# A change to a kernel

A Trainium2 kernel in raw Bass. Each change is traced through the code before it is run; then its result is given, and at the end why.

## The inputs

From the reference program:

~~~python
kernel_name = 'mk_gps_d1_gnn_r8_93bc4c'
~~~

The reference program's inputs, by name, type and shape:

~~~text
x: float32 [6250, 256]
src: int32 [106250]
dst: int32 [106250]
edge_weight: float32 [106250]
edge_weight_n2: float32 [106250]
L0_gnn_weight_low: float32 [256, 256]
L0_gnn_weight_high: float32 [256, 256]
L0_gnn_weight_mlp: float32 [256, 256]
L0_gnn_att_vec_low: float32 [256, 1]
L0_gnn_att_vec_high: float32 [256, 1]
L0_gnn_att_vec_mlp: float32 [256, 1]
L0_gnn_att_vec: float32 [3, 3]
L0_mix_w_qkv: float32 [256, 768]
L0_mix_b_qkv: float32 [768]
L0_mix_kln_g: float32 [32]
L0_mix_kln_b: float32 [32]
L0_mix_vln_g: float32 [32]
L0_mix_vln_b: float32 [32]
L0_mix_w1: float32 [256, 256]
L0_mix_b1: float32 [256]
L0_mix_w2: float32 [256, 256]
L0_mix_b2: float32 [256]
L0_ffn_attention_mask: float32 [8, 1, 1, 512]
L0_ffn_wr: float32 [256, 1]
L0_ffn_br: float32 [1]
L0_ffn_w1: float32 [256, 1024]
L0_ffn_b1: float32 [1024]
L0_ffn_w2: float32 [1024, 256]
L0_ffn_b2: float32 [256]
~~~

## The kernel

This version passes the check below. Parts that the changes do not touch are left out, as marked.

~~~python
from contextlib import ExitStack
import concourse.bass as bass
from concourse import mybir
F32 = mybir.dt.float32
F16 = mybir.dt.float16
I32 = mybir.dt.int32
U16 = mybir.dt.uint16
BF16 = mybir.dt.bfloat16
ALU = mybir.AluOpType
ACT = mybir.ActivationFunctionType
# ... lines 11 to 17 stand in the diff
GS = 10
# ... lines 19 to 26 stand in the diff
    return bass.ds(start, size)
def wait(eng, sem, value):
    if isinstance(value, int) and value <= 0:
        return
    eng.wait_ge(sem, value)
def build(nc, a, out):
    N, D = a["x"].shape
    E = a["src"].shape[0]
    HID = a["L0_ffn_w1"].shape[1]
    T = -(-N // P)
    TAIL = N - (T - 1) * P
    NB = 2 * T
    KD = D // P
    KF = HID // P
    HEADS, HC = 8, 32
    G = -(-E // (P * BB))
# ... lines 43 to 46 left out
    UNITS = GC // 2
    STEPS = PR * UNITS
    CAP = 2 * STEPS
    CHUNKS = G * STEPS
# ... lines 51 to 58 stand in the diff
    EARLY = 3
    Q = T // 2
    NW = 27
    FOUR = 4
    NQ = -(-T // FOUR)
# ... lines 64 to 70 stand in the diff
        sems = {}
        def S(name):
            if name not in sems:
                sems[name] = ctx.enter_context(nc.semaphore(name))
            return sems[name]
# ... lines 76 to 78 left out
        arena_a = sb("arena", [P, AW])
        def place_at(at, shape, dt=F32):
            n = 1
            for m in shape[1:]:
                n *= m
            width = n if dt in (F32, I32) else -(-n // 2)
            assert at + width <= AW, (at, shape)
            flat = arena_a[0:shape[0], at:at + width]
            if dt != F32:
                flat = flat.bitcast(dt)
            if len(shape) == 2:
                return flat
            names = "abcd"[:len(shape) - 1]
            return flat.rearrange(f"p ({' '.join(names)}) -> p {' '.join(names)}", **dict(zip(names, shape[1:])))
        class Region:
            def __init__(self, at):
                self.at = at
            def take(self, shape, dt=F32):
                t = place_at(self.at, shape, dt)
                n = 1
                for m in shape[1:]:
                    n *= m
                self.at += n if dt in (F32, I32) else -(-n // 2)
                return t
        base = sb("base", [P, T * D])
        side = sb("side", [P, T * D])
# ... lines 105 to 107 left out
        MIXED = r1.at
# ... lines 109 to 119 left out
        SORTED = r1.at
        oh = r1.take([P, BB, NB], BF16)
        prod = r1.take([P, BB, NB + GS], F16)
# ... lines 123 to 126 left out
        diag = r1.take([P, NB])
        rankf = r1.take([P, GROUPS * NB], F16)
        stage_rec = r1.take([P, 2, GC * 4])
        iota_q = r1.take([P, STEPS], U16)
        r2 = Region(MIXED)
        w1f = r2.take([P, KD, HID])
        w2f = r2.take([P, KF, D])
        wlow = r2.take([P, KD, D])
        whigh = r2.take([P, KD, D])
        att_rows = r2.take([P, 2, D])
# ... lines 137 to 144 stand in the diff
        cand = r2.take([P, 15])
        cnt = r2.take([P, 15])
        thr = r2.take([P, 2, 5])
# ... lines 148 to 159 stand in the diff
        def lead_take(where, shape, dt=F32):
            n = 1
            for m in shape[1:]:
                n *= m
            width = n if dt in (F32, I32) else -(-n // 2)
            at = lead[where]
            lead[where] = at + width
            assert lead[where] <= T * D
            flat = (base if where == "base" else side)[0:shape[0], at:at + width]
            if dt != F32:
                flat = flat.bitcast(dt)
            if len(shape) == 2:
                return flat
            names = "abcd"[:len(shape) - 1]
            return flat.rearrange(f"p ({' '.join(names)}) -> p {' '.join(names)}", **dict(zip(names, shape[1:])))
        digit = lead_take("base", [P, 3, SLOTS], I32)
        h12 = lead_take("base", [P, 2, SLOTS], BF16)
        oh2 = lead_take("base", [P, SLOTS * H2], BF16)
        oh1 = lead_take("side", [P, SLOTS * H1], BF16)
        grid = lead_take("base", [P, H1, HG], I32)
        grid_eq = lead_take("base", [P, H1, HG])
        jmask = lead_take("base", [P, HG])
        hmask = lead_take("base", [P, H1])
        spread = lead_take("base", [P, H2, H1, H2])
        hsel = lead_take("base", [P, G * H2, HG])
        hcnt = lead_take("base", [P, G, H2])
        cnt_i = lead_take("base", [P, G], I32)
        cnt_b = lead_take("base", [P, G], I32)
# ... lines 188 to 196 left out
        ddi = lead_take("base", [P, G], I32)
        dlo = lead_take("base", [P, G], I32)
        pclip = lead_take("side", [1, NR])
        pint = lead_take("side", [1, NR], I32)
        ptab = lead_take("side", [1, NR], I32)
        pparts = lead_take("side", [1, 3, T], I32)
        halfdiff = lead_take("side", [P, P])
        wqkv = lead_take("side", [P, KD, 3 * D])
        bqkv = lead_take("side", [P, 3 * D])
        wkv = lead_take("side", [P, KD, 2 * D])
        wq = lead_take("side", [P, KD, D])
        bkv = lead_take("side", [P, 2 * D])
        bkv3 = lead_take("side", [P, 2 * D], BF16)
        row32 = lead_take("side", [P, P], I32)
# ... lines 211 to 220 left out
        before = sb("before", [P, P], BF16)
# ... lines 222 to 239 left out
        packed = sb("packed", [1, T], I32)
# ... lines 241 to 265 left out
        here_nodes = sb("here_nodes", [P, 2, BK])
        sg = sb("sg", [P, 8, 3])
        nr = sb("nr", [P, 8])
        nri = sb("nri", [P, 2], I32)
# ... lines 270 to 276 left out
        bank = [ctx.enter_context(nc.psum_tensor(f"bank{i}", [P, 512], F32)) for i in range(8)]
        psT = bank[2].rearrange("p (k u n) -> p k u n", k=KD, u=2)
        KVB = (3, 4, 6, 7)
        RANKS = GROUPS * NB
        DEST = 320
        block = ctx.enter_context(nc.Block())
        def schedule(eng, slot):
            for n in range(2):
                slot(n, n, n, n + 1, n - 1, None, None)
            with eng.Fori(1, 5) as it:
                for par in range(2):
                    n = 2 * it + par
                    slot(n, par, n, n + 1, n - 1, None, None)
            for n in range(10, MIX + 2):
                slot(n, n % 2, n if n < NQ else None, n + 1 if n + 1 < NQ else None, n - 1 if n - 1 < NQ else None,
                     n - MIX if n >= MIX else None, n - MIX - 1 if n > MIX else None)
            with eng.Fori(8, 12) as it:
                for par in range(2):
                    n = 2 * it + par
                    slot(n, par, None, None, None, n - MIX, n - MIX - 1)
            for n in range(24, G):
                slot(n, n % 2, None, None, None, n - MIX if n - MIX < NQ else None, n - MIX - 1)
        def tiles_of(a):
# ... lines 300 to 319 stand in the diff
            stage(2, True, True, True, False)
            with eng.Fori(3, T) as i:
                stage(i, True, True, True, True)
# ... lines 323 to 327 left out
        def quad_rows(dram, a):
            v = dram[ds(a * FOUR * P, FOUR * P), :] if not isinstance(a, int) else dram[a * FOUR * P:(a + 1) * FOUR * P, :]
# ... lines 330 to 334 left out
        def _(sp):
            sp.wait_ge(S("raw_padded"), 3)
            for k, name in ((0, "src"), (3, "dst"), (1, "edge_weight"), (2, "edge_weight_n2")):
                v = a[name]
                dst = raw[:, k, :].bitcast(I32) if k in (0, 3) else raw[:, k, :]
                sem = S("src_loaded") if k == 0 else S("raw_loaded")
                with nc.allow_non_contiguous_dma(reason="the few edges beyond whole columns"):
# ... lines 342 to 344 left out
            sp.dma_start(bqkv[:, :], a["L0_mix_b_qkv"].rearrange("(o n) -> o n", o=1).to_broadcast([P, 3 * D])).then_inc(S("qkv_loaded"), 16)
            def load_x(a, par):
                wait(sp, S("xn_ready"), a - 1)
                sp.sem_inc(S("sp_tick"), 1)
# ... lines 349 to 353 left out
            def store_xn(a):
                sp.wait_ge(S("xn_ready"), a + 1)
                sp.sem_inc(S("sp_tick"), 1)
# ... lines 357 to 362 left out
            cols = dict(reason="biases by partition")
            sp.dma_start(att_mlp[:, :], a["L0_gnn_att_vec_mlp"].rearrange("d o -> o d").to_broadcast([P, D])).then_inc(S("w_loaded"), 16)
            sp.dma_start(br[:, :], a["L0_ffn_br"].rearrange("(o n) -> o n", o=1).to_broadcast([P, 1])).then_inc(S("w_loaded"), 16)
            sp.dma_start(att9[:, :], a["L0_gnn_att_vec"].rearrange("(o a) b -> o (a b)", o=1).to_broadcast([P, 9])).then_inc(S("w_loaded"), 16)
            for r, t in ((a["L0_mix_vln_g"], gam_v), (a["L0_mix_vln_b"], bet_v)):
                sp.dma_start(t[:, :], r.rearrange("(o n) -> o n", o=1).to_broadcast([P, HC])).then_inc(S("w_loaded"), 16)
            with nc.allow_non_contiguous_dma(**cols):
# ... lines 370 to 381 left out
            sp.dma_start(b2m[:, :], a["L0_mix_b2"].rearrange("(o n) -> o n", o=1).to_broadcast([P, D])).then_inc(S("w_loaded"), 16)
# ... lines 383 to 385 left out
            with sp.Fori(1, 5) as it:
                for par in range(2):
                    store_xn(2 * it + par)
                    load_x(2 * it + par + 2, par)
# ... lines 390 to 395 left out
            def load_mix(a, par):
                wait(sp, S("l3_ready"), a - 1)
                sp.sem_inc(S("sp_tick"), 1)
                one = tiles_of(a) == 1
                if one:
# ... lines 401 to 404 left out
                sp.sem_inc(S("sp_tick"), 1)
                wait(sp, S("mxt_done"), 2 * a)
                sp.sem_inc(S("sp_tick"), 1)
                if one:
# ... lines 409 to 413 left out
            with sp.Fori(1, 6) as it:
                for par in range(2):
                    load_mix(2 * it + par, par)
# ... lines 417 to 421 left out
            sp.dma_start(x1[:, :], a["L0_ffn_b2"].rearrange("(o n) -> o n", o=1).to_broadcast([P, D])).then_inc(S("b2f_loaded"), 16)
            for k, name in enumerate(("L0_gnn_att_vec_low", "L0_gnn_att_vec_high")):
                sp.dma_start(att_rows[:, k, :], a[name].rearrange("d o -> o d").to_broadcast([P, D])).then_inc(S("rows_loaded"), 16)
            sp.dma_start(wr[:, :], a["L0_ffn_wr"].rearrange("d o -> o d").to_broadcast([P, D])).then_inc(S("rows_loaded"), 16)
# ... lines 426 to 444 stand in the diff
            relay(0, 0)
            relay(0, 1)
            with sp.Fori(1, COLS // RR) as kk:
                relay(kk, 0)
                relay(kk, 1)
            for u in range(-(-(COLS % RR) // GR)):
                relay(COLS // RR, u, min(GR, COLS % RR - u * GR))
# ... lines 452 to 460 left out
        def _(pool):
            def const(ins):
                ins.then_inc(S("const"), 1)
            pool.memset(raw[:, 0, :].bitcast(I32)[:, FULL:SLOTS], NB * BK).then_inc(S("raw_padded"), 1)
            pool.memset(raw[:, 3, :].bitcast(I32)[:, FULL:SLOTS], 0).then_inc(S("raw_padded"), 1)
            pool.memset(raw[:, 1:3, FULL:SLOTS], 0.0).then_inc(S("raw_padded"), 1)
            const(pool.iota(grid[:, :, :], pattern=[[HG, H1], [1, HG]], base=0, channel_multiplier=-1))
# ... lines 468 to 491 left out
            def scatter(g, par):
                pool.wait_ge(S("rec_staged"), g + 1)
                pool.sem_inc(S("pool_tick"), 1)
                pool.wait_ge(S("idx_ready"), g + 1)
                pool.sem_inc(S("pool_tick"), 1)
                for u in range(UNITS):
                    pool.indirect_dma_start(
                        rec_dram, bass.IndirectOffsetOnAxis(ap=idx[0:PR, par, u:u + 1], axis=0),
                        stage_rec[0:PR, par, u * 8:(u + 1) * 8], None).then_inc(S(f"scattered{par}"), 16)
            with pool.Fori(0, G // 2) as it:
                scatter(2 * it, 0)
                scatter(2 * it + 1, 1)
            pool.wait_ge(S("xn_stored"), 16 * NQ)
            pool.wait_ge(S("mix_read"), NQ)
            pool.wait_ge(S("l3_ready"), NQ)
            def gather(kk, columns=RR):
                for v in range(columns):
# ... lines 509 to 521 stand in the diff
            gather(COLS // RR, COLS % RR)
            pool.wait_ge(S("w_ready"), T)
            pool.affine_select(out=wkey[:, T - 1:T], in_=wall[:, T - 1:T], compare_op=ALU.is_ge, fill=SENTINEL,
                               base=TAIL - 1, pattern=[[0, 1]], channel_multiplier=-1).then_inc(S("w_masked"), 1)
        @block.vector
        def _(dve):
            chain = [0]
            def step(ins, do_wait=True):
                chain[0] += 1
                ins.then_inc(S("dve_step"), 1)
                if do_wait:
                    dve.wait_ge(S("dve_step"), chain[0])
            dve.wait_ge(S("raw_padded"), 3)
            dve.wait_ge(S("src_loaded"), 16 * 2)
            src_i = raw[:, 0, :].bitcast(I32)
            step(dve.tensor_scalar(digit[:, 0, :], src_i, 6, None, ALU.logical_shift_right), False)
            step(dve.tensor_scalar(digit[:, 1, :], src_i, 9, None, ALU.logical_shift_right), False)
            step(dve.tensor_scalar(digit[:, 2, :], src_i, 6, H2 - 1, ALU.logical_shift_right, ALU.bitwise_and))
            step(dve.tensor_copy(h12[:, 0, :], digit[:, 1, :]), False)
            step(dve.tensor_copy(h12[:, 1, :], digit[:, 2, :]))
            for k, (o, w) in enumerate(((oh1, H1), (oh2, H2))):
# ... lines 543 to 552 left out
            for k in range(H2):
                w = H1 if k < NB - (H1 - 1) * H2 else H1 - 1
                step(dve.tensor_copy(spread[:, k, 0:w, k], hmask[:, 0:w]), False)
            step(dve.tensor_scalar(neg98[:, :], ident[:, NB:NB + 1], -1.0, None, ALU.mult), False)
            step(dve.tensor_copy(iota32[:, :], row32[:, :]), False)
            step(dve.tensor_copy(bkt[:, :], digit[:, 0, :]))
            step(dve.tensor_tensor(earlier[:, :, :], iota_b[:, 0:GS].unsqueeze(2).to_broadcast([P, GS, GS]),
                                   iota_b[:, 0:GS].unsqueeze(1).to_broadcast([P, GS, GS]), ALU.is_gt), False)
            step(dve.tensor_scalar(nbase[:, :], ramp[:, 0:NB], float(BK), None, ALU.mult), False)
            step(dve.tensor_copy(io64[:, :], ramp[:, 0:BK]), False)
            dve.wait_ge(S("raw_loaded"), 16 * 6)
            step(dve.tensor_copy(raw[:, 0, :], src_i), False)
            step(dve.tensor_copy(raw[:, 3, :], raw[:, 3, :].bitcast(I32)))
            step(dve.scalar_tensor_tensor(raw[:, 0, FULL:SLOTS], bkt[:, FULL:SLOTS], float(NB), raw[:, 0, FULL:SLOTS],
                                          ALU.is_lt, ALU.mult), False)
            M = H1 * HG
            PER = 10
            dve.wait_ge(S("hist_done"), 1)
            for n in range(0, G, PER):
                w = min(PER, G - n) * H2
                step(dve.tensor_tensor(hsel[0:M, n * H2:n * H2 + w, :],
                                       bank[2 + n // PER][0:M, 0:w * HG].rearrange("p (b j) -> p b j", j=HG),
                                       jmask[0:M, :].unsqueeze(1).to_broadcast([M, w, HG]), ALU.mult))
# ... lines 576 to 591 left out
            dve.wait_ge(S("gstart_ready"), 1)
            step(dve.tensor_copy(gstart[0:NR, :], bank[6][0:NR, 64:65]))
            dve.scalar_tensor_tensor(delta[0:NR, :], excl[0:NR, :], gstart[0:NR, 0:1], lposs[0:NR, :],
                                     ALU.add, ALU.subtract).then_inc(S("delta_ready"), 1)
# ... lines 596 to 605 stand in the diff
            step(dve.tensor_copy(ddi[0:NR, :], bank[7][0:NR, 0:G]))
            step(dve.tensor_scalar(dlo[0:NR, :], ddi[0:NR, :], 255, None, ALU.bitwise_and))
            step(dve.tensor_tensor(dig[0:NR, :, 0], ddi[0:NR, :], dlo[0:NR, :], ALU.subtract), False)
            step(dve.tensor_copy(dig[0:NR, :, 1], dlo[0:NR, :]))
# ... lines 610 to 612 left out
            def one_hot(g):
                dve.tensor_scalar(diag[0:NB, :], ident[0:NB, 0:NB], lpo[0:NB, ds(g, 1)], None, ALU.mult)
                for s in range(GROUPS):
                    ins = dve.tensor_tensor(oh[:, s * GS:(s + 1) * GS, :], bkt[:, ds(g * BB + s * GS, GS)].unsqueeze(2).to_broadcast([P, GS, NB]),
                                            iota_b[:, 0:NB].unsqueeze(1).to_broadcast([P, GS, NB]), ALU.is_equal)
                ins.then_inc(S("oh_ready"), 1)
            def find_ties(g):
                b = bkt3[:, ds(g * GROUPS, GROUPS), :]
                dve.tensor_tensor(same4, b.unsqueeze(3).to_broadcast([P, GROUPS, GS, GS]),
                                  b.unsqueeze(2).to_broadcast([P, GROUPS, GS, GS]), ALU.is_equal).then_inc(S("same_set"), 1)
                dve.wait_ge(S("same_set"), g + 1)
                dve.tensor_tensor(prod4[:, :, :, NB:NB + GS], same4, earlier[:, :, :].unsqueeze(1).to_broadcast([P, GROUPS, GS, GS]),
                                  ALU.mult).then_inc(S("ties_set"), 1)
            def pick_rank(g):
                dve.wait_ge(S("rank_copied"), g + 1)
                dve.tensor_tensor(prod4[:, :, :, 0:NB], oh[:, :, :].rearrange("p (s j) b -> p s j b", s=GROUPS),
                                  rankf[:, :].rearrange("p (s b) -> p s b", s=GROUPS).unsqueeze(2).to_broadcast([P, GROUPS, GS, NB]),
                                  ALU.mult).then_inc(S("prod_set"), 1)
            def place(g, par):
                dve.wait_ge(S("prod_set"), g + 1)
                dve.wait_ge(S("ties_set"), g + 1)
                with nc.allow_low_precision(reason="whole numbers below 2 ** 13"):
# ... lines 635 to 638 left out
                if not (isinstance(g, int) and g < 2):
                    dve.wait_ge(S("quot_ready"), GROUPS * g - GROUPS)
                dve.tensor_tensor(p32[:, par, :], posi[:, :], gci[:, :], ALU.subtract).then_inc(S("pos_ready"), 1)
            def cells(g):
                dve.tensor_tensor(cell[:, :, :], gci[:, :].unsqueeze(2).to_broadcast([P, BB, GC]),
                                  ramp[:, 0:GC].unsqueeze(1).to_broadcast([P, BB, GC]), ALU.is_equal).then_inc(S("cell_hot"), 1)
            def cell_records(g):
                dve.wait_ge(S("cell_hot"), g + 1)
                wait(dve, S("quot_used"), GROUPS * g)
                for s in range(GROUPS):
                    t = slice(s * GS, (s + 1) * GS)
                    dve.tensor_tensor(cellrec[:, t, :].rearrange("p t (f c) -> p t f c", f=4),
                                      cell[:, t, :].unsqueeze(2).to_broadcast([P, GS, 4, GC]),
                                      raw[:, :, ds(g * BB + s * GS, GS)].rearrange("p f t -> p t f").unsqueeze(3).to_broadcast([P, GS, 4, GC]),
                                      ALU.mult).then_inc(S("cellrec_ready"), 1)
            def step_mask(g):
                wait(dve, S("dest_done"), g)
                dve.tensor_scalar(steps[0:NT, :], iota_q[0:NT, :], lq[0:NT, ds(g, 1)], None, ALU.is_ge).then_inc(S("steps_set"), 1)
            def destinations(g, par):
                dve.wait_ge(S("dest_done"), g + 1)
                if not (isinstance(g, int) and g < 2):
# ... lines 660 to 693 left out
            def ln_moments(a, par):
# ... lines 695 to 699 left out
                dve.sem_inc(S("dve_tick"), 1)
# ... lines 701 to 738 left out
            def mix_out(a, par):
# ... lines 740 to 749 left out
                dve.tensor_tensor(xl[:, par, 0:m, :], side[:, ds(FOUR * a * D, m * D)].rearrange("p (t d) -> p t d", d=D),
                                  att_mlp[:, :].unsqueeze(1).to_broadcast([P, m, D]), ALU.mult).then_inc(S("l3_prod"), 1)
                dve.wait_ge(S("l3_prod"), a + 1)
                dve.tensor_reduce(l3[:, ds(FOUR * a, m)], xl[:, par, 0:m, :], AX.X, ALU.add).then_inc(S("l3_ready"), 1)
            def slot(g, par, kv, ln, post, mix, mixed):
                more = not (isinstance(g, int) and g == G - 1)
# ... lines 756 to 776 left out
                if isinstance(g, int) and g == NQ:
                    fold_w1()
                if more:
# ... lines 780 to 782 left out
                if more:
                    find_ties(g + 1)
                step_mask(g)
            def fold_kv():
# ... lines 787 to 795 left out
                gv = gam_v[:, :].unsqueeze(1).to_broadcast([P, nh, HC])
                bv1 = bet_v[:, :].unsqueeze(1).to_broadcast([P, P // HC, HC])
# ... lines 798 to 800 left out
                step(dve.tensor_scalar(kv_row[:, KD:2 * KD], bet_k[:, 0:1].to_broadcast([P, KD]), float(N), None, ALU.mult))
# ... lines 802 to 827 left out
            ln_moments(0, 0)
            ln_apply(0, 0)
            schedule(dve, slot)
# ... lines 831 to 858 stand in the diff
                    ins.then_inc(S("pa"), 1)
                    dve.wait_ge(S("pa"), n0 + k)
                dve.tensor_copy(lg[:, 2:3], l3[:, ds(i, 1)])
# ... lines 862 to 867 left out
                nxt(dve.scalar_tensor_tensor(att_prod[:, :, :], sg[:, 0, :].unsqueeze(1).to_broadcast([P, 3, 3]), 1.0, att_neg[:, :, :],
# ... lines 869 to 879 left out
                nxt(dve.scalar_tensor_tensor(x1[:, :], lh[:, 0:D], sg[:, 1, 0:1], base[:, ds(i * D, D)], ALU.mult, ALU.add), 8)
                dve.scalar_tensor_tensor(ybuf[:, :], lh[:, D:2 * D], sg[:, 1, 1:2], x1[:, :], ALU.mult, ALU.add).then_inc(S("lh_used"), 1)
                dve.wait_ge(S("lh_used"), i + 1)
                nxt(dve.scalar_tensor_tensor(x1[:, :], side[:, ds(i * D, D)], sg[:, 1, 2:3], ybuf[:, :], ALU.mult, ALU.add), 9)
                nxt(dve.bn_stats(st6[:, :], x1[:, :]), 10)
                dve.sem_inc(S("dve_tick"), 1)
# ... lines 886 to 888 left out
                nxt(dve.tensor_scalar(nri[:, 0:1], nr[:, 0:1].bitcast(I32), 1, None, ALU.logical_shift_right), 13)
                dve.tensor_scalar(nri[:, 1:2], nri[:, 0:1], -1.0, float(0x5F3759DF), ALU.mult, ALU.add).then_inc(S("x1_guess"), 1)
            def post_b(i):
# ... lines 892 to 895 left out
                dve.tensor_tensor(base[:, ds(i * D, D)], x1[:, :], x2n[:, :], ALU.add)
                dve.tensor_tensor_reduce(out=ybuf[:, :], in0=x2n[:, :], in1=wr[:, :], scale=1.0, scalar=0.0,
                                         op0=ALU.mult, op1=ALU.add, accum_out=nr[:, 5:6]).then_inc(S("w_sum"), 1)
                dve.wait_ge(S("w_sum"), i + 1)
                dve.tensor_scalar(wall[:, ds(i, 1)], nr[:, 5:6], br[:, 0:1], None, ALU.add).then_inc(S("w_ready"), 1)
                dve.wait_ge(S("w_ready"), i + 1)
# ... lines 902 to 922 stand in the diff
            wb = wkey[:, :].bitcast(I32)
            step(dve.tensor_scalar(keyi[:, 0, :], wb, 31, -2147483648, ALU.arith_shift_right, ALU.bitwise_or))
            step(dve.tensor_tensor(keyi[:, 1, :], wb, keyi[:, 0, :], ALU.bitwise_xor))
            step(dve.tensor_scalar(keyi[:, 2, :], keyi[:, 1, :], 16, None, ALU.logical_shift_right), False)
# ... lines 927 to 932 left out
            for part in range(2):
                key = keyf[:, 0 if part == 0 else 2, :]
                for r in range(4):
                    unit = float(16 ** (3 - r))
                    step(dve.tensor_scalar(cand[:, :], iota15[:, :], unit, thr[:, part, r:r + 1], ALU.mult, ALU.add))
                    step(dve.tensor_tensor(cmpb[:, :, :], key.unsqueeze(1).to_broadcast([P, 15, T]),
                                           cand[:, :].unsqueeze(2).to_broadcast([P, 15, T]), ALU.is_ge))
                    dve.tensor_reduce(cnt[:, :], cmpb[:, :, :], AX.X, ALU.add).then_inc(S("cnt_ready"), 1)
# ... lines 941 to 944 left out
                    step(dve.tensor_scalar(thr[:, part, r + 1:r + 2], kc[:, 15:16], unit, thr[:, part, r:r + 1], ALU.mult, ALU.add))
                if part == 0:
# ... lines 947 to 968 left out
            with dve.Fori(0, T) as i:
                dve.scalar_tensor_tensor(base[:, ds(i * D, D)], side[:, ds(i * D, D)], mask[:, ds(i, 1)],
                                         base[:, ds(i * D, D)], ALU.mult, ALU.add).then_inc(S("out_ready"), 1)
        @block.scalar
        def _(act):
            def quotients(g, s, par):
                at = (par + s) % 2
# ... lines 976 to 987 left out
            def stage_records(g, par):
# ... lines 989 to 994 left out
                act.activation(staged[:, :, 3:4].bitcast(I32), moved[:, :, 3:4], ACT.Copy).then_inc(S("rec_staged"), 1)
            def copy_xt(a, pr, n, done, ready):
                act.wait_ge(S(done), 2 * a + pr + 1)
                act.activation(xt[:, pr, :, 0:n, :], psT[:, :, 0:n, :], ACT.Copy).then_inc(S(ready), 1)
# ... lines 999 to 1021 left out
            def relu_mlp(a, pr, n):
                act.wait_ge(S("mlp_psum"), 2 * a + pr + 1)
                act.activation(side[:, ds((FOUR * a + 2 * pr) * D, n * D)], bank[5][:, 0:n * D], ACT.Relu).then_inc(S("mlp_ready"), 1)
            def slot(g, par, kv, ln, post, mix, mixed):
                more = not (isinstance(g, int) and g == G - 1)
# ... lines 1027 to 1064 left out
            def gelu(i, part):
                act.wait_ge(S("f1_psum"), 2 * i + part + 1)
# ... lines 1067 to 1069 left out
            def stage(i, here, before1, before2, before3):
                if before1:
                    act.wait_ge(S("acc_b"), i)
# ... lines 1073 to 1083 left out
                if before2:
                    act.wait_ge(S("xt_psum"), i - 1)
                    act.activation(x2t[:, :, :].rearrange("p k n -> p (k n)"), bank[6][:, 0:D], ACT.Copy).then_inc(S("x2t_ready"), 1)
                if here:
                    act.wait_ge(S("acc_a"), i + 1)
# ... lines 1089 to 1106 left out
                if before3:
                    act.wait_ge(S("y_psum"), i - 2)
                    act.wait_ge(S("w_ready"), i - 2)
                    act.activation(side[:, ds((i - 3) * D, D)], bank[7][:, 0:D], ACT.Copy, scale=wall[:, ds(i - 3, 1)]).then_inc(S("y_ready"), 1)
# ... lines 1111 to 1115 left out
        def _(pe):
            def mm(out_, lhsT, rhs, start, stop, **kw):
                return pe.matmul(out_, lhsT, rhs, start=start, stop=stop, **kw)
# ... lines 1119 to 1121 left out
            pe.wait_ge(S("digits_ready"), H1 + H2)
# ... lines 1123 to 1134 left out
            mm(bank[6][0:NR, 32:32 + G], before_f[0:NR, 0:NR], runs[0:NR, :], True, True).then_inc(S("lpos_ready"), 1)
            pe.wait_ge(S("totals_ready"), 1)
            mm(bank[6][0:NR, 64:65], before_f[0:NR, 0:NR], incl[0:NR, G - 1:G], True, True)
            mm(bank[6][0:1, 128:128 + NR], incl[0:NR, G - 1:G], before_f[0:NR, 0:NR], True, True).then_inc(S("gstart_ready"), 1)
            pe.wait_ge(S("delta_ready"), 1)
            mm(bank[7][0:NR, 0:G], halfdiff[0:NR, 0:NR], delta[0:NR, :], True, True).then_inc(S("diff_ready"), 1)
# ... lines 1141 to 1153 left out
            def chunk_dests(g):
                pe.wait_ge(S("steps_set"), g + 1)
                pe.wait_ge(S("rank_copied"), G if isinstance(g, int) and g == G - 1 else g + 2)
# ... lines 1157 to 1173 left out
            def transposes(a, pr, n, done, ready):
                wait(pe, S(ready), 2 * a + pr)
# ... lines 1176 to 1178 left out
                ins.then_inc(S(done), 1)
# ... lines 1180 to 1243 left out
            def kv_tail():
                add_kv(NQ - 1, 0, TAIL)
                W = D + 2 * KD
                mm(bank[5][:, 0:W], zero_b[:, 0:P], zero_b[:, 0:W], False, True, skip_group_check=True).then_inc(S("kv_summed"), 1)
            def slot(g, par, kv, ln, post, mix, mixed):
                more = not (isinstance(g, int) and g == G - 1)
                no_batch = isinstance(g, int) and g == 0
# ... lines 1251 to 1269 left out
                if isinstance(g, int) and g == NQ:
# ... lines 1271 to 1275 left out
                if post is not None and not (isinstance(g, int) and g == NQ):
# ... lines 1277 to 1295 left out
                if more:
                    ranks(g + 1)
            schedule(pe, slot)
            permute(G - 1, 1, 1)
            permute(G - 1, 2, 1)
            chunk_dests(G - 1)
# ... lines 1302 to 1316 stand in the diff
                    for k in range(KD):
                        ins = mm(bank[4 + part][:, (f % 4) * P:(f % 4 + 1) * P], w1f[:, k, f * P:(f + 1) * P], x2t[:, k, :],
                                 k == 0, k == KD - 1)
                return ins
            def down(lo, hi):
                for f in range(lo, hi):
                    ins = mm(bank[7][:, 0:D], fh[:, f, :], w2f[:, f, :], False, f == KF - 1)
# ... lines 1324 to 1330 stand in the diff
                        for h in range(2):
                            ins = pe.transpose(bank[2][:, k * D + h * P:k * D + (h + 1) * P], agg[:, h, k * P:(k + 1) * P], ident[:, :])
                    ins.then_inc(S("at_psum"), 1)
                if before3:
                    wait(pe, S("y_ready"), i - 3)
                    mm(bank[7][:, 0:D], ones_b[0:65, :], b2f3[0:65, :], True, False)
# ... lines 1337 to 1342 left out
                if before1:
                    pe.wait_ge(S("aggt_ready"), i)
                    wait(pe, S("lh_ready"), i - 1)
                    for v, w in enumerate((wlow, whigh)):
                        for k in range(KD):
                            ins = mm(bank[3][:, v * D:(v + 1) * D], aggt[:, k, v, :], w[:, k, :], k == 0, k == KD - 1)
# ... lines 1349 to 1355 stand in the diff
                    pe.wait_ge(S("x2t_ready"), i - 1)
                    for part in range(2):
# ... lines 1358 to 1366 stand in the diff
            def search_early():
                for r in range(EARLY):
                    count_total(r)
# ... lines 1370 to 1373 left out
            mm(bank[0][:, 64:64 + T], before[:, :], eqb[:, :], True, True)
            mm(bank[0][:, 128:128 + T], ones_b[:, :], eqb[:, :], True, True)
            mm(bank[0][:, 200:201], ones_f[:, :], kc[:, 1:2], True, True).then_inc(S("eq_done"), 1)
_INS = ["x", "src", "dst", "edge_weight", "edge_weight_n2",
# ... lines 1378 to 1396 left out
~~~

## The check

Each version is built for the chip and then run in the instruction-level simulator with its race detector on. The run must end, and the outputs must be finite and agree with the reference within bounds. A version can fail by a data race, a semaphore race, a deadlock, NaN or inf, wrong values, a read of memory that it has not written, or a refusal by the build. The simulator fills memory that was never written with NaN and refuses most reads of bytes that still belong to an earlier tile. The race detector takes semaphore waits and drains, with what follows from them, as order. Queue order serves between TensorE's matmuls and transposes, except in the row-tile case below; on another engine it does not order a compute instruction's write after an earlier compute instruction's read, whatever the distance. It also counts as data races, when nothing orders them, two engines on one PSUM bank and 32-partition quadrant, reads included; two matmuls from different row tiles of one tiling mode into one bank and quadrant; and two Pool instructions in which different Q7 cores both read or both write the same 16 partitions, the cores being counted from each operand's start partition. A wait on an engine's compute instruction covers its earlier compute instructions. Most reads of SBUF or PSUM bytes last written under another tensor's name are refused, padding included.

## Change 1, to the kernel above

~~~diff
--- before.py
+++ after.py
@@ -11,7 +11,7 @@
 AX = mybir.AxisListType
 P = 128
 BK = 64
-HALF = 8
+HALF = 16
 H1, H2 = 13, 8
 HG = 6
 BB = 30
@@ -19,8 +19,8 @@
 GROUPS = BB // GS
 GC = 32
 OFF = 2016
-GR = 16
-RR = 32
+GR = 32
+RR = 64
 EPS = 1e-5
 SENTINEL = -3.0e38
 def ds(start, size):
@@ -51,8 +51,8 @@
     NT = NB + 1
     NR = H1 * H2
     COLS = 2 * -(-(E + NB * G) // (2 * P))
-    PAIRS = COLS // 2
-    PBITS = (PAIRS - 1).bit_length()
+    CBITS = (COLS - 1).bit_length()
+    SEL = 12
     NG = -(-COLS // HALF)
     SCAT = 16 * UNITS
     KEEP = max(1, int(0.5 * N)) - 1
@@ -64,7 +64,7 @@
     MIX = NQ + 1
     assert D == 256 and HID == 1024 and T == 49 and NB < NT <= NR and G % 2 == 0 and G == 28
     assert BB * P + NB <= PR * GC and T == FOUR * (NQ - 1) + 1 and G == 2 * MIX and BB * P + NB - OFF <= 2048 and OFF % GC == 0 and BB % HG == 0 and FULL < SLOTS
-    assert CHUNKS * 2 < 2 ** 17 and NG * HALF * P // 2 <= CHUNKS and (COLS - GR) % 2 == 0 and (NB * BK) // (BK * H2) < H1
+    assert CHUNKS * 2 < 2 ** 17 and 3 * CBITS < 31 and GR > 4 and NG * HALF * P // 2 <= CHUNKS and (COLS - GR) % 2 == 0 and (NB * BK) // (BK * H2) < H1
     xn_dram = nc.dram_tensor("xn_rows", (N, D), F32).ap()
     rec_dram = nc.dram_tensor("sorted_records", (CHUNKS, 8), F32).ap()
     with ExitStack() as ctx:
@@ -137,8 +137,8 @@
         wr = r2.take([P, D])
         x1 = r2.take([P, D])
         x2n = r2.take([P, D])
-        cmpb = r2.take([P, 15, T])
         rring = r2.take([P, RR, 4])
+        x2t = r2.take([P, KD, P])
         wkey = r2.take([P, T])
         keyi = r2.take([P, 4, T], I32)
         keyf = r2.take([P, 4, T])
@@ -148,12 +148,12 @@
         mask = r2.take([P, T])
         assert r2.at <= SORTED
         r2 = Region(SORTED)
+        cmpb = place_at(SORTED, [P, 15, T])
         gring = r2.take([P, GR, D])
-        msel = r2.take([P, 4, P])
+        msel = r2.take([P, SEL, P])
         agg = r2.take([P, 2, D])
         aggt = r2.take([P, KD, 2, P])
         lh = r2.take([P, 2 * D])
-        x2t = r2.take([P, KD, P])
         lg_prod = r2.take([P, 2, D])
         fh = r2.take([P, KF, P])
         lead = {"base": 0, "side": 0}
@@ -300,20 +300,22 @@
             return 1 if isinstance(a, int) and a == NQ - 1 else FOUR
         def pairs_of(a):
             return ((0, 1),) if tiles_of(a) == 1 else ((0, 2), (1, 2))
-        def pair_ranges(eng, i):
-            v = eng.value_load(packed[0:1, ds(i, 1)], min_val=0, max_val=2 ** (3 * PBITS) - 1)
-            one = 2 ** PBITS
-            return [eng.snap(e, min_val=0, max_val=PAIRS - 1) for e in (v % one, (v // one) % one, v // (one * one))]
-        def bucket_pairs(eng, lo, hi, body):
-            body(lo, 0, True)
-            more = eng.snap(hi - lo, min_val=0, max_val=PAIRS - 1)
-            twos = eng.snap(more // 2, min_val=0, max_val=PAIRS // 2)
-            with eng.If(twos > 0):
-                with eng.Fori(0, twos) as t:
-                    body(lo + 2 * t + 1, 1, False)
-                    body(lo + 2 * t + 2, 0, False)
+        def col_ranges(eng, i):
+            v = eng.value_load(packed[0:1, ds(i, 1)], min_val=0, max_val=2 ** (3 * CBITS) - 1)
+            one = 2 ** CBITS
+            return [eng.snap(e, min_val=0, max_val=COLS - 1) for e in (v % one, (v // one) % one, v // (one * one))]
+        def bucket_cols(eng, lo, hi, side, body):
+            body(lo, 1, 8 + 2 * side, True)
+            more = eng.snap(hi - lo, min_val=0, max_val=COLS - 1)
+            fours = eng.snap(more // 4, min_val=0, max_val=COLS // 4)
+            with eng.If(fours > 0):
+                with eng.Fori(0, fours) as t:
+                    body(lo + 4 * t + 1, 2, 4 * side, False)
+                    body(lo + 4 * t + 3, 2, 4 * side + 2, False)
+            with eng.If(more % 4 > 1):
+                body(lo + (more & (2 ** CBITS - 4)) + 1, 2, 4 * side, False)
             with eng.If(more % 2 > 0):
-                body(hi, 1, False)
+                body(hi, 1, 9 + 2 * side, False)
         def pipeline(eng, stage, before_end=None):
             stage(0, True, False, False, False)
             stage(1, True, True, False, False)
@@ -426,19 +428,19 @@
             for par in range(2):
                 sp.wait_ge(S(f"scattered{par}"), SCAT * (G // 2))
             def load_records(group, ring):
-                src = rec_dram[ds(group * (P * HALF // 2), P * HALF // 2), :] if not isinstance(group, int) else \
-                    rec_dram[group * P * HALF // 2:(group + 1) * P * HALF // 2, :]
-                sp.dma_start(rring[:, ring * HALF:(ring + 1) * HALF, :].rearrange("p (t c) f -> p t (c f)", c=2),
-                             src.rearrange("(t p) f -> p t f", p=P)).then_inc(S(f"records{ring}"), 16)
+                flat = rec_dram.rearrange("c (h f) -> (c h) f", f=4)
+                src = flat[ds(group * (P * HALF), P * HALF), :] if not isinstance(group, int) else flat[group * P * HALF:(group + 1) * P * HALF, :]
+                with nc.allow_non_contiguous_dma(reason="one record to a partition"):
+                    sp.dma_start(rring[:, ring * HALF:(ring + 1) * HALF, :], src.rearrange("(t p) f -> p t f", p=P)).then_inc(S(f"records{ring}"), 16)
             for r in range(4):
                 load_records(r, r)
             def relay(kk, u, columns=GR):
                 k = 2 * kk + u
-                for j in range(columns):
-                    sp.wait_ge(S(f"gathered{j}"), 16 * k + 16)
-                    sp.sem_inc(S("g_ready"), 1)
-                    if j == GR // 2 - 1 and not (isinstance(k, int) and k == 0):
-                        sp.wait_ge(S("pair_free"), 8 * k + 1)
+                for j in range(columns // 2):
+                    sp.wait_ge(S(f"gathered{j}"), 32 * k + 32)
+                    sp.sem_inc(S("g_ready"), 2)
+                    if j == GR // 4 - 1 and not (isinstance(k, int) and k == 0):
+                        sp.wait_ge(S("col_free"), GR * k + 2)
                         for v in range(2):
                             if not (isinstance(k, int) and 2 * k + 2 + v >= NG):
                                 load_records(2 * k + 2 + v, 2 * (1 - u) + v)
@@ -509,13 +511,13 @@
                     if v % HALF == 0:
                         pool.wait_ge(S(f"records{v // HALF}"), 16 * kk + 16)
                         pool.sem_inc(S("pool_tick"), 1)
-                    free = 16 * kk + v // 2 - GR // 2 + 2
-                    if v % 2 == 0 and not (isinstance(free, int) and free <= 1):
-                        pool.wait_ge(S("pair_free"), free)
+                    free = RR * kk + v + 1 - GR + 4
+                    if v % 2 == 0 and not (isinstance(free, int) and free <= 0):
+                        pool.wait_ge(S("col_free"), free)
                         pool.sem_inc(S("pool_tick"), 1)
                     pool.indirect_dma_start(
                         gring[:, v % GR, :], None, xn_dram,
-                        bass.IndirectOffsetOnAxis(ap=rring[:, v, 3:4].bitcast(I32), axis=0)).then_inc(S(f"gathered{v % GR}"), 16)
+                        bass.IndirectOffsetOnAxis(ap=rring[:, v, 3:4].bitcast(I32), axis=0)).then_inc(S(f"gathered{v % GR // 2}"), 16)
             gather(0)
             with pool.Fori(1, COLS // RR) as kk:
                 gather(kk)
@@ -596,10 +598,10 @@
             step(dve.tensor_copy(pclip[:, :], bank[6][0:1, 128:128 + NR]))
             step(dve.memset(pclip[:, NB:NR], float(COLS * P - 1)))
             step(dve.tensor_copy(pint[:, :], pclip[:, :]))
-            step(dve.tensor_scalar(ptab[:, :], pint[:, :], 8, None, ALU.logical_shift_right))
+            step(dve.tensor_scalar(ptab[:, :], pint[:, :], 7, None, ALU.logical_shift_right))
             for k in range(3):
                 part = ptab[:, k:k + 2 * T].rearrange("p (t u) -> p t u", u=2)[:, :, 0]
-                step(dve.tensor_scalar(pparts[:, k, :], part, PBITS * k, None, ALU.logical_shift_left))
+                step(dve.tensor_scalar(pparts[:, k, :], part, CBITS * k, None, ALU.logical_shift_left))
             step(dve.tensor_tensor(packed[:, :], pparts[:, 0, :], pparts[:, 1, :], ALU.bitwise_or))
             dve.tensor_tensor(packed[:, :], packed[:, :], pparts[:, 2, :], ALU.bitwise_or).then_inc(S("ptab_ready"), 1)
             dve.wait_ge(S("diff_ready"), 1)
@@ -831,28 +833,29 @@
             destinations(G - 1, 1)
             dve.wait_ge(S("ptab_ready"), 1)
             dve.wait_ge(S("rows_loaded"), 16 * 3)
-            def select(b, pair, k, first):
-                it = dve.snap(pair + b)
-                gathered = dve.snap(2 * pair + 2)
-                at = dve.snap((pair % (RR // 2)) * 8)
+            def select(b, col, n, at_slot, first):
+                it = dve.snap(col + b)
+                gathered = dve.snap(col + n)
+                at = dve.snap((col % RR) * 4)
                 flat = rring[:, :, :].rearrange("p s f -> p (s f)")
-                free = dve.snap(2 * it + 2 if first else 2 * it)
+                free = dve.snap(it + 2 if first else it + 1)
                 dve.wait_ge(S("g_ready"), gathered)
                 dve.wait_ge(S("sel_used"), free)
-                for j in range(2):
-                    dve.scalar_tensor_tensor(msel[:, 2 * k + j, :].rearrange("p (v n) -> p v n", v=2), here_nodes[:, :, :],
-                                             flat[:, ds(at + 4 * j, 1)],
-                                             flat[:, ds(at + 4 * j + 1, 2)].unsqueeze(2).to_broadcast([P, 2, BK]),
+                for j in range(n):
+                    a_j = at if j == 0 else dve.snap(((col + j) % RR) * 4)
+                    dve.scalar_tensor_tensor(msel[:, at_slot + j, :].rearrange("p (v n) -> p v n", v=2), here_nodes[:, :, :],
+                                             flat[:, ds(a_j, 1)],
+                                             flat[:, ds(a_j + 1, 2)].unsqueeze(2).to_broadcast([P, 2, BK]),
                                              ALU.is_equal, ALU.mult).then_inc(S("sel_ready"), 1)
                 if not first:
-                    dve.sem_inc(S("pair_free"), 1)
-            def bucket(b, lo, hi):
+                    dve.sem_inc(S("col_free"), n)
+            def bucket(b, lo, hi, side_of):
                 if not (isinstance(b, int) and b == 0):
-                    dve.wait_ge(S("sel_ready"), 2 * (lo + b) + 2)
+                    dve.wait_ge(S("sel_ready"), lo + b + 1)
                 dve.tensor_scalar(here_nodes[:, :, :], io64[:, :].unsqueeze(1).to_broadcast([P, 2, BK]), nbase[:, ds(b, 1)], None,
                                   ALU.add).then_inc(S("nodes_set"), 1)
                 dve.wait_ge(S("nodes_set"), b + 1)
-                bucket_pairs(dve, lo, hi, lambda pair, k, first: select(b, pair, k, first))
+                bucket_cols(dve, lo, hi, side_of, lambda col, n, slot, first: select(b, col, n, slot, first))
             def post_a(i):
                 n0 = 13 * i
                 def nxt(ins, k):
@@ -902,21 +905,21 @@
             def stage(i, here, before1, before2, before3):
                 if here:
                     dve.sem_inc(S("dve_tick"), 1)
-                    lo, mid, hi = pair_ranges(dve, i)
+                    lo, mid, hi = col_ranges(dve, i)
                 if before2:
                     post_b(i - 2)
                 if here:
-                    bucket(2 * i, lo, mid)
+                    bucket(2 * i, lo, mid, 0)
                 if before1:
                     post_a(i - 1)
                 if here:
-                    bucket(2 * i + 1, mid, hi)
+                    bucket(2 * i + 1, mid, hi, 1)
             dve.wait_ge(S("b2f_loaded"), 16)
             three_parts(b2f3[:, :], x1[:, :], x2n[:, :], ybuf[:, 0:D // 2].bitcast(BF16))
             dve.sem_inc(S("b2f_ready"), 1)
             step(dve.tensor_scalar(att_neg[:, :, :], att9[:, :].rearrange("p (a b) -> p b a", a=3), -1.0 / 12.0, None, ALU.mult))
             step(dve.memset(const_1_5[:, :], 1.5))
-            dve.sem_inc(S("sel_ready"), 2)
+            dve.sem_inc(S("sel_ready"), 1)
             pipeline(dve, stage)
             step(dve.tensor_copy(wkey[:, 0:T - 1], wall[:, 0:T - 1]))
             dve.wait_ge(S("w_masked"), 1)
@@ -1302,15 +1305,16 @@
             pe.wait_ge(S("ptab_ready"), 1)
             pe.wait_ge(S("ffn_loaded"), 16 * 4)
             pe.wait_ge(S("rec_staged"), G)
-            def sum_pair(b, pair, k, first, acc):
-                ready = pe.snap(2 * (pair + b) + 2)
-                at = (pair % (GR // 2)) * (2 * D)
-                gathered = [gring[:, :, :].rearrange("p s d -> p (s d)")[:, ds(at + j * D, D)] for j in range(2)]
-                for j in range(2):
+            def sum_cols(b, col, n, at_slot, first, acc):
+                ready = pe.snap(col + b + 1)
+                gathered = [pe.snap(((col + j) % GR) * D) for j in range(n)]
+                rows = gring[:, :, :].rearrange("p s d -> p (s d)")
+                for j in range(n):
                     pe.wait_ge(S("sel_ready"), ready + j + 1)
-                    mm(acc[:, 0:D], msel[:, 2 * k + j, :], gathered[j], first and j == 0, False, skip_group_check=True).then_inc(S("sel_used"), 1)
-            def bucket(b, lo, hi, acc, done):
-                bucket_pairs(pe, lo, hi, lambda pair, k, first: sum_pair(b, pair, k, first, acc))
+                    mm(acc[:, 0:D], msel[:, at_slot + j, :], rows[:, ds(gathered[j], D)], first and j == 0, False,
+                       skip_group_check=True).then_inc(S("sel_used"), 1)
+            def bucket(b, lo, hi, side_of, acc, done):
+                bucket_cols(pe, lo, hi, side_of, lambda col, n, slot, first: sum_cols(b, col, n, slot, first, acc))
                 mm(acc[:, 0:1], zero_b[:, 0:P], zero_b[:, 0:1], False, True, skip_group_check=True).then_inc(S(done), 1)
             def up(part):
                 for f in range(part * KF // 2, (part + 1) * KF // 2):
@@ -1324,7 +1328,7 @@
                 return ins
             def stage(i, here, before1, before2, before3):
                 if here:
-                    lo, mid, hi = pair_ranges(pe, i)
+                    lo, mid, hi = col_ranges(pe, i)
                 if before1:
                     pe.wait_ge(S("agg_b"), i)
                     for k in range(KD):
@@ -1349,7 +1353,7 @@
                     ins.then_inc(S("lh_psum"), 1)
                 if here:
                     wait(pe, S("agg_a"), i)
-                    bucket(2 * i, lo, mid, bank[0], "acc_a")
+                    bucket(2 * i, lo, mid, 0, bank[0], "acc_a")
                 if before3:
                     down(0, KF).then_inc(S("y_psum"), 1)
                 if before2:
@@ -1358,9 +1362,9 @@
                         up(part).then_inc(S("f1_psum"), 1)
                 if here:
                     wait(pe, S("agg_b"), i)
-                    bucket(2 * i + 1, mid, hi, bank[1], "acc_b")
+                    bucket(2 * i + 1, mid, hi, 1, bank[1], "acc_b")
             pe.wait_ge(S("b2f_ready"), 1)
-            pe.sem_inc(S("sel_used"), 2)
+            pe.sem_inc(S("sel_used"), 3)
             def count_total(r):
                 pe.wait_ge(S("cnt_ready"), r + 1)
                 mm(bank[0][:, 0:15], ones_f[:, :], cnt[:, :], True, True).then_inc(S("cnt_total"), 1)
~~~

### Trace

1. Hunks in order.
- `HALF` 8 to 16, `GR` 16 to 32, `RR` 32 to 64: sizes of `rring`, `gring` and the record groups.
- `PAIRS`, `PBITS` give way to `CBITS`; `SEL = 12`.
- The assert gains `3 * CBITS < 31` and `GR > 4`.
- `cmpb` leaves the MIXED region and overlays `gring` at `SORTED`; `x2t` moves into MIXED; `msel` has 12 slots.
- `col_ranges`, `bucket_cols`: single columns, slots 0-7 for pairs, 8-11 for singles.
- `load_records` puts one record on each partition; `relay` waits `gathered{j}` at `32 * k + 32`, adds 2 to `g_ready`, waits `col_free`.
- `gather`: new `free`; two gathers share `gathered{v % GR // 2}`.
- `ptab` shift 7, packing by `CBITS`.
- `select` and `bucket` on DVE: new `sel_used`, `sel_ready`, `col_free` counts; `sel_ready` starts at 1.
- `sum_cols` and `bucket` on PE; `sel_used` starts at 3.

2. Sizes. G = 28 puts E in (103680, 107520]; NB * G = 2744, so COLS lies in 832..862 and CBITS = 10; 30 < 31 holds. NG is at most 54, so 54 * 1024 = 55296 <= CHUNKS = 28 * PR * 16 with PR >= 124 (3938 <= PR * 32), that is 55552. The asserts hold. `gring` grows by 4096 words and `msel` by 1024; `AW` is left out, so the total cannot be formed.

3. Numbering. Bucket b covers lo..hi and the next begins at hi, so select number s = col + b is consecutive. After select s, `sel_ready` = s + 2 and, after its matmul, `sel_used` = s + 4. PE waits `ready + j + 1` = s + j + 2: exactly its own select. The DVE `bucket` wait `lo + b + 1` is the completion of select s - 1, which orders the rewrite of `here_nodes` after its readers. The columns of `bucket_cols` with more = 7: lo; lo+1..lo+4; `more & 1020` = 4 gives lo+5, lo+6; then hi = lo+7. Each column appears once.

4. `msel` reuse: is the last matmul reader of a slot done before the rewrite? A non-first body waits `sel_used >= it + 1`, that is matmul s - 3 done; a first body waits `it + 2`, matmul s - 2.
- Loop: slots 0,1 at s, s+1, slots 2,3 at s+2, s+3. The next trip at s' = s+4 needs s+1 = s' - 3. Slots 2,3 at s+6 need s+3. Both are met exactly.
- The `more % 4 > 1` body follows at s+4 on slots 0,1: same count.
- Slots 8 + 2*side: last used two buckets earlier, at s - 2 at the latest, and the first wait covers s - 2.
- Slots 9 + 2*side and the pair slots: between two uses lie the first of the other side and the first of this bucket, so the reader is at s - 3 at the latest.
At s = 0 the wait is 2 <= 3, and no select waits for its own matmul, so this pair of semaphores cannot lock.

5. `col_free`. It rises by n for non-first bodies only; first columns are lo_0 = 0 or the previous hi, so after the body ending at column e the value is e. `sem_inc` is a sequencer instruction: the Trainium skill, "PSUM — Partial Sum Buffer", says such an increment waits only for dispatch of earlier instructions, not completion. It therefore carries only the preceding waits: `sel_used >= it + 1`, matmul of select col + b - 3.

6. `gring` reuse. At even column c Pool waits `col_free >= c - 27`, then overwrites the slots of columns c - 32 and c - 31. The increment that meets the wait has e >= c - 27 and start col >= e - 1 >= c - 28. It covers selects up to col + b - 3. Column c - 31 read in bucket b' <= b has number c - 31 + b' <= c - 28 + b - 3. Covered with no slack. A first read of a boundary column has the same form with its own bucket; a later bucket only rereads columns >= e, which are not overwritten.

7. Does that wait match one increment? The value moves by 1 or 2, so odd targets c - 27 can be jumped: a pair ending at e = c - 26 takes the count from c - 28 to c - 26. All increments come from the DVE sequencer in program order, so the increment that meets the wait is the same on every schedule. How the simulator treats a jumped value, the Trainium skill does not say. In the old code the increments were 1 and met exactly, so this is a new exposure, not a shown fault. SP waits `32 * k + 2` in the same way.

8. Progress. DVE needs `g_ready >= col + n`. With c = col + n - 1, Pool needs `col_free >= c - 27`, and the value is already col - 1. For the relay: at j = 7 of round k, `g_ready` = 32k + 16, and SP waits `col_free >= 32k + 2`, reachable with columns up to 32k + 3. An odd `col + n` is passed by the step of 2, again from one sequencer. No cycle. Tail: COLS is even, so `columns // 2` covers all columns.

9. Shared `gathered{j}`. Columns 2j and 2j+1 each add 16, and SP waits for the full `32k + 32`. The Trainium skill, "DMA: Bandwidth & Descriptors", warns that later DMAs on the same semaphore can fill the count. Round k+1 on this semaphore is column c' = 32(k+1) + 2j, issued after `col_free >= c' - 27` = 32k + 2j + 5, whose body waited `g_ready` >= 32k + 2j + 6 or so, beyond SP's increment to 32k + 2j + 2. So SP's wait precedes the next round.

10. `rring` reload. In round k >= 1, groups 2k+2, 2k+3 replace groups 2k-2, 2k-1, columns 32k-32..32k-1; group mod 4 equals `2 * (1 - u) + v` (k = 1: groups 4, 5 into rings 0, 1). Gather readers: SP waited all of round k-1. DVE readers: `col_free >= 32k + 2` means start col >= 32k + 1, hence 32k + 2 for a single or 32k + 1 for a pair; the covered select is 32k - 2 + b in the pair case. Column 32k - 1 in bucket b has number 32k - 1 + b. That is one beyond.

11. Test of the gap. A non-first pair at 32k+1, 32k+2 in bucket b. If lo <= 32k - 1, columns 32k-1 and 32k were selected in bucket b at s - 2 and s - 1, with s = 32k + 1 + b. The wait `sel_used >= s + 1` covers matmul s - 3 only, column 32k - 2. No `sel_ready` wait lies inside a bucket. The select at s - 2 reads `flat` at slot (32k-1) % 64 as pointer scalar, and the DMA into ring `2 * (1 - u) + 1` overwrites that slot. Other paths to SP: `gathered{7}` of round k follows Pool's wait `col_free >= 32k + 14 - 27`, earlier still. Nothing orders the read before the write. In the old code `pair_free >= 8k + 1` followed `sel_used >= 2 * it`, value 2s with start 2, covering pair s - 2, which for pair 8k+1 is pair 8k-1: it closed. The new count falls one short.

12. How likely is the alignment? Buckets average about 850 / 98, near 9 columns; pairs start at lo + odd, so 32k+1 starts a pair when lo is even and the bucket spans it with lo <= 32k - 2. About 25 rounds offer this, each with a chance near a third, so it occurs almost surely.

13. `cmpb` over `gring`: written after the pipeline; PE reads are covered through `w_ready` chains, and every gathered column is consumed if hi reaches COLS - 1, which the `pclip` memset gives for the last bucket. The `before_end` use is in lines left out. `x2t` in MIXED is written after the mixing phase.

14. Weighing. The build asserts hold; space is unknown but small against the arena. The jumped semaphore values are possible objections only. The unordered DVE read of column 32k-1 in `rring` against SP's `load_records` write follows from printed lines. The forecast is a data race on `rring` at the first round with that alignment.

Verdict before the run: it fails with a data race (chance of passing: 14 in 100).

### Result

The version failed with a data race.

~~~text
RaceCondition: Single-core race (core 0)
WRITE(arena) without proper synchronization with prior op READ(arena) which is DVE instruction #1857, but this WRITE is only synchronized with DVE instructions through #1856. The current op is SDMA packets on HWDGE queue of SP (qSPDynamicHW) engines 0,1,2,3,4,5,6,7,8,9,10,11,12,13,14,15 (#120 on engine 0).
Prior Instruction I-4650 : DVE TensorScalarPtr out=[dt.float32@arena_set+20548:[[24440, 128], [1, 128]]] in=[dt.float32@here_nodes_set:[[128, 128], [1, 128]], dt.float32@arena_set:R[DVE_tmp_4659][[24440, 128], [1, 1]], dt.float32@arena_set:R[DVE_tmp_4665][[24440, 128], [1, 2], [0, 64]]] op0=AluOpType.is_equal reverse0=False op1=AluOpType.mult reverse1=False apply_transpose=False is_tensor_scalar_addr=False is_scalar_tensor_tensor=True is_tensor_tensor_scan=False negate_second_output=False  update:S[sel_ready]++1
Current Instruction I-381 :  SP DMACopy out=[dt.float32@arena_set+10372:[[24440, 128], [4, 16], [1, 4]], R64[SP_bcreg0_lo:SP_bcreg0_hi]] in=[dt.float32@sorted_records_set:R[SP_tmp_379][[4, 128], [512, 16], [1, 4]], R64[SP_bcreg0_lo:SP_bcreg0_hi]] queue=qSPDynamicHW mode=Copy oob_is_err=True cce_op=AluOpType.bypass single_packet=False ant_dge_precooked=True  update:S[records3]+=16
~~~

## Trying a fix

Step 11 found it: the WRITE is `load_records` with `update:S[records3]`, the READ is I-4650, a `select` reading `rring`; coverage ends at #1856, one short of #1857. SP must wait until a body starting at 32k+2 has counted, so target `GR * k + 3`.

~~~diff
--- before.py
+++ after.py
@@ -441,5 +441,5 @@
                     sp.sem_inc(S("g_ready"), 2)
                     if j == GR // 4 - 1 and not (isinstance(k, int) and k == 0):
-                        sp.wait_ge(S("col_free"), GR * k + 2)
+                        sp.wait_ge(S("col_free"), GR * k + 3)
                         for v in range(2):
                             if not (isinstance(k, int) and 2 * k + 2 + v >= NG):
~~~

A value of 32k + 3 means a body starting at 32k + 2 or later, so its `sel_used` wait covers select 32k - 1 + b, the last reader of the replaced group. `g_ready` already stands at 32k + 16 there, so no deadlock follows. The target can be jumped by a pair, but one engine increments in order. Pool's `free` recounts exactly. What remains is a later fault, in values or in the `cmpb` overlay, that this race hid. Chance of passing: 83 in 100.

The patched version passed the check.

The run confirms that waiting for `GR * k + 3` ends the reported race and that no other fault shows behind it; the patched version was not run on a chip. The patch cures the fault with the smallest target on this semaphore that always covers the select of column 32k - 1. Where a single column ends at 32k + 2, the old target already covered that select, and SP now waits for one non-first body more. No part of the change is given up. Pool's `free` needs no mending.

## Why change 1 failed

The rule comes from the check: a DMA write must be ordered after each earlier compute instruction's read of the same bytes by semaphore waits or drains, with what follows from them. `dve.sem_inc(S("col_free"), n)` is a sequencer increment, so it carries only the waits before it, not the selects just issued.

In the kernel before the change, `8 * k + 1` covered pair 8k - 1, the last one overwritten.

On a chip no semaphore orders the pair either. The select is next in a FIFO queue and likely ends before the DMA's first byte; not run.

The trace in hindsight. Steps 10 and 11 decided it, with the right cause; the counts recompute. Step 10 omits the pair starting at 32k + 2, which is safe.

Step 14's "small against the arena" is false: `gring` and `msel` grow by 5120 words against a row of 24440, about a fifth; the build accepted it.

Step 12's "chance near a third" was a guess. Step 13 rested on left-out lines for `cmpb` and `x2t`.

Step 7's "new exposure" is none: an increment that a wait did not count is safe when it is ordered after the increments counted, and all of `col_free` comes from one sequencer in order. The patched version keeps the increments of 2, the shared `gathered{j}` and the `cmpb` overlay, and it passed; that settles nothing about the chip.

To carry over. When a change alters the unit or step of a "free" semaphore raised by a sequencer `sem_inc`, recount for every waiter which reader the increment covers through the waits before it. Take the earliest start index that can meet the target, and compare the last reader that its waits cover with the last reader of the slots overwritten.
